# Three-layer compressed interaction network with linear read-out, batch 512

A Trainium2 kernel in raw Bass, and a series of changes to it. Each change is traced through the code, then its result is given.

The kernel folds the last two layers and the read-out weights into one set of quadratic weights, so that each output is a constant plus a sum, over features and the 16 inner positions, of `c1` times `q`, both quadratic forms in the inputs. The 8192 columns are handled in 8 units of 1024, each cut into 7 chunks of paired products: the vector engine forms a chunk in `xb_z`, the scalar engine rounds it into `z_high`, and the vector engine puts the remainder into `z_low`. The tensor engine multiplies each chunk by the first weights into `c1_ps` and, `LAG` chunks later, by the folded weights into `q_ps`. The folded weights are made at the start: five d groups pass from `d_ps` to `w2_d`, are stored to `d_dram`, and are gathered back by DMA. Each engine runs its own program, and explicit semaphores order everything between them.

## The reference

~~~python
import numpy as np
import jax
import jax.numpy as jnp
def _softmax(x, axis=-1):
    return jax.nn.softmax(x, axis=axis)
def _gelu(x):
    return jax.nn.gelu(x, approximate=True)
def _silu(x):
    return jax.nn.silu(x)
def _sigmoid(x):
    return jax.nn.sigmoid(x)
def _layernorm(x, axis=-1, eps=1e-05):
    m = jnp.mean(x, axis=axis, keepdims=True)
    v = jnp.var(x, axis=axis, keepdims=True)
    return (x - m) / jnp.sqrt(v + eps)
def _scatter_add(tgt, idx, src, axis=0):
    return tgt.at[idx].add(src)
def _segment_sum(src, seg, n):
    return jax.ops.segment_sum(src, seg, n)
kernel_name = 'mk_rec_standalone_d1_rec_r8_704400'
def setup_inputs(seed: int=0):
    np.random.seed(seed)
    _w = jnp.asarray
    def _rec_inputs():
        import jax
        import jax.numpy as jnp
        _rk = jax.random.key(seed)
        r_inputs = -0.00103678 + 1.00048 * jax.random.normal(jax.random.fold_in(_rk, 1), (512, 40, 16), jnp.float32)
        return r_inputs
    r_inputs = _rec_inputs()
    def _L0_rec_setup():
        import jax, jax.numpy as jnp
        import numpy as np
        B, M, D = (256, 40, 16)
        UNITS = [100, 100, 100]
        W_SCALE = 0.05
        key = jax.random.key(seed)
        ks = jax.random.split(key, 6)
        inputs = jax.random.normal(ks[0], (B, M, D), dtype=jnp.float32)
        W0 = jax.random.normal(ks[1], (M, M, UNITS[0]), dtype=jnp.float32) * W_SCALE
        W1 = jax.random.normal(ks[2], (M, UNITS[0], UNITS[1]), dtype=jnp.float32) * W_SCALE
        W2 = jax.random.normal(ks[3], (M, UNITS[1], UNITS[2]), dtype=jnp.float32) * W_SCALE
        b0 = jnp.zeros((UNITS[0],), dtype=jnp.float32)
        b1 = jnp.zeros((UNITS[1],), dtype=jnp.float32)
        b2 = jnp.zeros((UNITS[2],), dtype=jnp.float32)
        lin_w = jax.random.normal(ks[4], (sum(UNITS), 1), dtype=jnp.float32) * W_SCALE
        lin_b = jnp.zeros((1,), dtype=jnp.float32)
        return {'inputs': inputs, 'W0': W0, 'W1': W1, 'W2': W2, 'b0': b0, 'b1': b1, 'b2': b2, 'lin_w': lin_w, 'lin_b': lin_b}
    _L0_rec_all = _L0_rec_setup()
    _L0_rec_in = {k: v for k, v in _L0_rec_all.items() if k in ('W0', 'W1', 'W2', 'b0', 'b1', 'b2', 'lin_w', 'lin_b')}
    del _L0_rec_all
    return {'r_inputs': r_inputs, 'L0_rec_W0': _L0_rec_in['W0'], 'L0_rec_W1': _L0_rec_in['W1'], 'L0_rec_W2': _L0_rec_in['W2'], 'L0_rec_b0': _L0_rec_in['b0'], 'L0_rec_b1': _L0_rec_in['b1'], 'L0_rec_b2': _L0_rec_in['b2'], 'L0_rec_lin_w': _L0_rec_in['lin_w'], 'L0_rec_lin_b': _L0_rec_in['lin_b']}
def reference(r_inputs, L0_rec_W0, L0_rec_W1, L0_rec_W2, L0_rec_b0, L0_rec_b1, L0_rec_b2, L0_rec_lin_w, L0_rec_lin_b):
    import jax
    import jax.numpy as jnp
    def _L0_rec_ref(inputs, W0, W1, W2, b0, b1, b2, lin_w, lin_b):
        import jax, jax.numpy as jnp
        import numpy as np
        B, M, D = (256, 40, 16)
        UNITS = [100, 100, 100]
        W_SCALE = 0.05
        Ws = [W0, W1, W2]
        bs = [b0, b1, b2]
        base = inputs
        curr = base
        logit = []
        for Wk, bk in zip(Ws, bs):
            z = jnp.einsum('bid,bjd->bdij', base, curr)
            curr = jnp.einsum('bdij,ijh->bhd', z, Wk) + bk[None, :, None]
            logit.append(curr)
        pooled = jnp.sum(jnp.concatenate(logit, axis=1), axis=-1)
        out = pooled @ lin_w + lin_b
        return out
    y = _L0_rec_ref(r_inputs, L0_rec_W0, L0_rec_W1, L0_rec_W2, L0_rec_b0, L0_rec_b1, L0_rec_b2, L0_rec_lin_w, L0_rec_lin_b)
    return y
_drawn_inputs = setup_inputs
def setup_inputs(seed=0):
    import zlib
    import numpy as np
    out = dict(_drawn_inputs(seed))
    spreads = {'L0_rec_b0': (0.0, 0.1), 'L0_rec_b1': (0.0, 0.292), 'L0_rec_b2': (0.0, 0.294)}
    factors = {}
    for name, (base, spread) in spreads.items():
        noise = np.random.default_rng([zlib.crc32(name.encode()), seed]).standard_normal(out[name].shape)
        drawn = base * np.exp(spread * noise) if base else spread * noise
        out[name] = jnp.asarray(drawn.astype(out[name].dtype))
    for name, factor in factors.items():
        out[name] = (out[name] * factor).astype(out[name].dtype)
    return out
~~~

## The kernel

This version passes the check below.

~~~python
from contextlib import ExitStack
import concourse.bass as bass
from concourse import mybir
B, M, D = 512, 40, 16
H = 100
F = M + 1
J = H + 1
T = 3
C = (F // 2 + 1) // T
P = F + 1
K = T * P
U = D // 2
N = 2 * B
NCH = U * C
SLOTS = 2 * C
LAG = 8
BODY = 2 * C
PRODUCT_AT = 20
C1_AT = 3 * C - LAG
VP = 4
VK = M // VP
VW = 1024
QT = 32
CONST_ROW = M // 4
GI = 5
LOWER = F // 2 + 1
UPPER = F - LOWER
NG = 5
GW = 1024
LAST = (F - 2 * GI * (NG - 1)) * J
W1_CUTS = (0, 1, 2, 3, NG)
DR = 64
LEFT = 2 * (C - 1)
RIGHT = P + T - 1 + C - 1 - F
DW = LEFT + F + RIGHT
DS = 6
WC_CUTS = (0, 1, 3, C)
WQ_CUTS = (0, 2, C)
PREP_CUTS = (0, 2, 4, C)
PREP_AT = (10, 12)
GATHER_AT = 8
GATHER = [(side, t, piece) for piece in range(len(WQ_CUTS) - 1) for t in range(T) for side in range(2)]
LOW_AT = 64
SW = 128 + C - 1
WARM = 20
E_AT = 0
Z_AT = E_AT + DR
ROW_AT = Z_AT + 2 * QT - 1
HOT_AT = ROW_AT + J
B2_AT = HOT_AT + QT
LB_AT = B2_AT + 1
SEL_AT = LB_AT + 1
SMALL = SEL_AT + SW
def build(nc, xa, xw, w0_pairs, w1x, w2h, small, out):
    fp32, f32r = mybir.dt.float32, mybir.dt.float32r
    ALU, ACT = mybir.AluOpType, mybir.ActivationFunctionType
    with ExitStack() as ctx:
        def sb(name, shape, dt=fp32):
            return ctx.enter_context(nc.sbuf_tensor(name, shape, dt))
        def sem(name):
            return ctx.enter_context(nc.semaphore(name))
        z_high = sb("z_high", [128, SLOTS, N], f32r)
        z_low = sb("z_low", [128, SLOTS, N], f32r)
        xb_z = sb("xb_z", [128, C, N])
        x_a = sb("x_a", [128, 2, N])
        wc_high = sb("wc_high", [128, C * J], f32r)
        wc_low = sb("wc_low", [128, C * J], f32r)
        wq_high = sb("wq_high", [128, C * J], f32r)
        wq_low = sb("wq_low", [128, C * J], f32r)
        pair_sb = sb("pair_sb", [128, 2 * C * J])
        w2_d = sb("w2_d", [128, VP * VW])
        w1_post = sb("w1_post", [128, (NG - 1) * GW + LAST])
        small_sb = sb("small_sb", [128, SMALL])
        select_r = sb("select_r", [K, SW], f32r)
        v_rows = sb("v_rows", [128, J])
        v_sb = sb("v_sb", [J, DR])
        const_sb = sb("const_sb", [1, 1])
        ones = sb("ones", [J, 1])
        warm_sb = sb("warm_sb", [128, B], mybir.dt.bfloat16)
        acc = sb("acc", [J, N])
        out_sb = sb("out_sb", [1, B])
        spread = small_sb[:, E_AT:E_AT + DR]
        lw3 = small_sb[0:H, Z_AT + QT - 1:Z_AT + QT]
        lw2_row = small_sb[0:H, ROW_AT:ROW_AT + J]
        lw2_hot = small_sb[0:H, HOT_AT:HOT_AT + QT]
        b2 = small_sb[0:H, B2_AT:B2_AT + 1]
        linb = small_sb[0:1, LB_AT:LB_AT + 1]
        select_sb = small_sb[0:K, SEL_AT:SEL_AT + SW]
        w0_sides = pair_sb.ap().rearrange("p (c s j) -> p c s j", s=2, j=J)
        q_sides = pair_sb.ap().rearrange("p (s n) -> p s n", s=2)
        x_split = z_high[:, SLOTS - 1, :]
        c1_sb = [w1_post[0:J, i * N:(i + 1) * N] for i in range(2)]
        prod = w1_post[0:J, 2 * N:3 * N]
        c1_ps = [ctx.enter_context(nc.psum_tensor(f"c1_ps{i}", [128, N], fp32)) for i in range(2)]
        q_ps = [ctx.enter_context(nc.psum_tensor(f"q_ps{i}", [128, N], fp32)) for i in range(2)]
        sel_ps = (q_ps[0], c1_ps[1])
        warm_ps = q_ps[1][:, 0:B]
        v_ps = q_ps[1][:, 0:J]
        vt_ps = q_ps[1][0:J, B:B + DR]
        const_ps = q_ps[1][0:1, N - 1:N]
        d_ps = [q_ps[1][:, i * B:i * B + GI * J] for i in range(2)]
        out_ps = c1_ps[0][0:1, 0:B]
        d_dram = nc.dram_tensor("d_dram", [DR, DW * J], fp32, kind="Internal")
        xb_loaded = [sem(f"xb_loaded{c}") for c in range(C)]
        xa_loaded = [sem(f"xa_loaded{i}") for i in range(2)]
        w0_loaded = [sem(f"w0_loaded{i}") for i in range(len(WC_CUTS) - 1)]
        w1_loaded = [sem(f"w1_loaded{i}") for i in range(len(W1_CUTS) - 1)]
        w2_loaded = [sem(f"w2_loaded{i}") for i in range(VP)]
        small_loaded, selected = sem("small_loaded"), sem("selected")
        d_stored, d_stored_pool = sem("d_stored"), sem("d_stored_pool")
        dpair_loaded = [sem(f"dpair_loaded{i}") for i in range(len(WQ_CUTS) - 1)]
        out_stored = sem("out_stored")
        v_multiplied, v_rows_copied = sem("v_multiplied"), sem("v_rows_copied")
        v_turned, v_copied = sem("v_turned"), sem("v_copied")
        const_done = sem("const_done")
        const_copied, select_rounded = sem("const_copied"), sem("select_rounded")
        dgroup_done, dgroup_copied = sem("dgroup_done"), sem("dgroup_copied")
        wc_sums, wc_highs, wc_ready = sem("wc_sums"), sem("wc_highs"), sem("wc_ready")
        wq_sums, wq_highs, wq_ready = sem("wq_sums"), sem("wq_highs"), sem("wq_ready")
        last_sums, last_highs, last_ready = sem("last_sums"), sem("last_highs"), sem("last_ready")
        filled, equals_cleared = sem("filled"), sem("equals_cleared")
        z_done, high_done, low_done = sem("z_done"), sem("high_done"), sem("low_done")
        c1_done, c1_psum_free, c1_copied = sem("c1_done"), sem("c1_psum_free"), sem("c1_copied")
        z_slots_free, q_psum_free = sem("z_slots_free"), sem("q_psum_free")
        xa_high, xa_split = sem("xa_high"), sem("xa_split")
        acc_done = sem("acc_done")
        last_q_done = sem("last_q_done")
        last_done, total_done, out_ready = sem("last_done"), sem("total_done"), sem("out_ready")
        block = ctx.enter_context(nc.Block())
        def gather_d(eng, side, t, piece):
            c0 = max(WQ_CUTS[piece], 1 if side == 1 and t == 0 else 0)
            c1 = WQ_CUTS[piece + 1]
            a, b = LEFT - (C - 1) * t, LEFT + t + c0
            row, column, c_step = (a, b, 1) if side == 0 else (b, a, DW)
            src = bass.AP(tensor=d_dram, offset=(row * DW + column) * J,
                          ap=[[(DW + 1) * J, P], [c_step * J, c1 - c0], [1, J]])
            eng.dma_start(q_sides[P * t:P * (t + 1), side, c0 * J:c1 * J].rearrange("p (c j) -> p c j", j=J), src
                         ).then_inc(dpair_loaded[piece], 16)
        def store_d(eng, upper, column, first, n, stored, rows=(0, DR)):
            r0, r1 = rows
            eng.dma_start(d_dram[r0:r1, column * J:(column + n) * J],
                         w2_d[DR * upper + r0:DR * upper + r1, first * J:(first + n) * J]).then_inc(stored, 16)
        def chunks(tile, c0, c1):
            return tile[0:K, c0 * J:c1 * J].rearrange("p (c j) -> p c j", j=J)
        @block.sync
        def _(sp):
            def load_xa(u, par):
                sp.dma_start(x_a[:, par, :], xa[:, bass.ds(u * N, N)]).then_inc(xa_loaded[par], 16)
            def load_xb(u, c):
                sp.dma_start(xb_z[:, c, :], xw[c:c + 128, bass.ds(u * N, N)]).then_inc(xb_loaded[c], 16)
            def load_w0(i):
                cols = slice(WC_CUTS[i] * 2 * J, WC_CUTS[i + 1] * 2 * J)
                sp.dma_start(pair_sb[:, cols], w0_pairs[:, cols]).then_inc(w0_loaded[i], 16)
            def load_w2(i):
                cols = slice(i * VW, (i + 1) * VW)
                sp.dma_start(w2_d[:, cols], w2h[:, cols]).then_inc(w2_loaded[i], 16)
            def load_w1(i):
                cols = slice(W1_CUTS[i] * GW, min(W1_CUTS[i + 1] * GW, (NG - 1) * GW + LAST))
                sp.dma_start(w1_post[:, cols], w1x[:, cols]).then_inc(w1_loaded[i], 16)
            load_xa(0, 0)
            load_xb(0, 0)
            load_w0(0)
            sp.dma_start(small_sb[:, :], small).then_inc(small_loaded, 16)
            for i in range(1, len(WC_CUTS) - 1):
                load_w0(i)
            for i in range(VP):
                load_w2(i)
            for i in range(len(W1_CUTS) - 1):
                load_w1(i)
            load_xa(1, 1)
            for c in range(2):
                sp.wait_ge(low_done, c + 1)
                load_xb(1, c)
            sp.wait_ge(dgroup_copied, 2)
            store_d(sp, 0, LEFT, 0, 2 * GI, d_stored)
            store_d(sp, 1, LEFT + LOWER, 0, 2 * GI, d_stored)
            store_d(sp, 0, LEFT + F, 0, RIGHT, d_stored, (32, DR))
            sp.wait_ge(dgroup_copied, 4)
            store_d(sp, 0, LEFT + 2 * GI, 2 * GI, 2 * GI, d_stored)
            store_d(sp, 1, LEFT + LOWER + 2 * GI, 2 * GI, 2 * GI, d_stored)
            sp.wait_ge(dgroup_copied, NG)
            store_d(sp, 0, LEFT + 4 * GI, 4 * GI, LOWER - 4 * GI, d_stored)
            sp.wait_ge(equals_cleared, 1)
            sp.wait_ge(d_stored, 16 * DS)
            sp.wait_ge(d_stored_pool, 16)
            for side, t, piece in GATHER:
                if piece == 1 and (side, t) == (0, 0):
                    sp.wait_ge(low_done, 3)
                    load_xb(1, 2)
                if side == 0 or piece > 0:
                    gather_d(sp, side, t, piece)
            for c in range(3, C):
                sp.wait_ge(low_done, c + 1)
                load_xb(1, c)
            with sp.Fori(0, U // 2 - 1) as it:
                for par in range(2):
                    u = it * 2 + (2 + par)
                    sp.wait_ge(z_done, (it * 2 + (1 + par)) * C)
                    load_xa(u, par)
                    for c in range(C):
                        sp.wait_ge(low_done, (it * 2 + (1 + par)) * C + (c + 1))
                        load_xb(u, c)
            sp.wait_ge(out_ready, 1)
            sp.dma_start(out, out_sb[:, :]).then_inc(out_stored, 16)
            sp.wait_ge(out_stored, 16)
        @block.vector
        def _(dve):
            def form(it, m):
                u, c = divmod(m, C)
                dve.wait_ge(xa_loaded[u % 2], it * 16 + 16 * (u // 2 + 1))
                if 0 < m < C:
                    dve.wait_ge(selected, m)
                    x_b = sel_ps[m % 2][0:K, :]
                else:
                    dve.wait_ge(xb_loaded[c], it * 32 + 16 * (u if c > 0 else u + 1))
                    x_b = xb_z[0:K, c, :]
                nc.vector.tensor_tensor(xb_z[0:K, c, :], x_a[0:K, u % 2, :], x_b, ALU.mult).then_inc(z_done, 1)
            def split(it, m):
                c = m % C
                dve.wait_ge(high_done, it * BODY + (m + 1))
                dve.wait_ge(z_slots_free, it * BODY + (m + 1))
                nc.vector.tensor_tensor(z_low[0:K, m % SLOTS, :], xb_z[0:K, c, :],
                                        z_high[0:K, m % SLOTS, :].bitcast(fp32), ALU.subtract).then_inc(low_done, 1)
            def product(it, u):
                dve.wait_ge(z_slots_free, it * BODY + (SLOTS + C * (u + 1)))
                dve.wait_ge(c1_copied, it * 2 + (u + 1))
                dve.wait_ge(acc_done, it * 2 + (u + 1))
                nc.vector.tensor_tensor(prod, q_ps[u % 2][0:J, :], c1_sb[u % 2], ALU.mult).then_inc(q_psum_free, 1)
                dve.wait_ge(q_psum_free, it * 2 + (u + 3))
                nc.vector.tensor_tensor(acc[:, :], acc[:, :], prod, ALU.add).then_inc(acc_done, 1)
            def last_product(cols):
                nc.vector.tensor_tensor(prod[:, cols], q_ps[1][0:J, cols], c1_sb[1][:, cols],
                                        ALU.mult).then_inc(last_done, 1)
            def split_x():
                dve.wait_ge(xa_high, 1)
                nc.vector.tensor_tensor(x_split[LOW_AT:K], x_a[LOW_AT:K, 0, :], x_split[LOW_AT:K].bitcast(fp32),
                                        ALU.subtract).then_inc(xa_split, 1)
            def first_weights(i):
                cols = slice(PREP_CUTS[i] * J, PREP_CUTS[i + 1] * J)
                dve.wait_ge(dpair_loaded[i], 16 * sum(g[2] == i for g in GATHER))
                nc.vector.tensor_tensor(q_sides[0:K, 0, cols], q_sides[0:K, 0, cols], q_sides[0:K, 1, cols],
                                        ALU.add).then_inc(wq_sums, 1)
                dve.wait_ge(wq_sums, i + 1)
                nc.vector.tensor_copy(wq_high[0:K, cols], q_sides[0:K, 0, cols]).then_inc(wq_highs, 1)
                dve.wait_ge(wq_highs, i + 1)
                nc.vector.tensor_tensor(wq_low[0:K, cols], q_sides[0:K, 0, cols], wq_high[0:K, cols].bitcast(fp32),
                                        ALU.subtract).then_inc(wq_ready, 1)
            def products(it, m0):
                for m in range(m0, m0 + BODY):
                    form(it, m)
                    if m == 0:
                        split_x()
                        split(it, 0)
                    if m >= PRODUCT_AT and (m - PRODUCT_AT) % C == 0:
                        product(it, (m - PRODUCT_AT) // C)
                    if m > 1:
                        split(it, m - 1)
                    if m in PREP_AT:
                        first_weights(PREP_AT.index(m))
            products(0, 0)
            with dve.Fori(0, NCH // BODY - 1) as it:
                products(it, BODY)
            split(0, NCH - 1)
            product(0, U - 2)
            dve.wait_ge(acc_done, U)
            nc.vector.tensor_tensor(acc[:, 0:B], acc[:, 0:B], acc[:, B:N], ALU.add).then_inc(acc_done, 1)
            dve.wait_ge(c1_copied, U)
            dve.wait_ge(last_q_done, 1)
            last_product(slice(0, B))
            dve.wait_ge(last_done, 1)
            dve.wait_ge(acc_done, U + 1)
            nc.vector.tensor_tensor(acc[:, 0:B], acc[:, 0:B], prod[:, 0:B], ALU.add).then_inc(acc_done, 1)
            dve.wait_ge(last_q_done, 2)
            last_product(slice(B, B + B // 2))
            last_product(slice(B + B // 2, N))
        @block.scalar
        def _(act):
            def round_high(it, m):
                act.wait_ge(z_done, it * BODY + (m + 1))
                act.wait_ge(z_slots_free, it * BODY + (m + 1))
                nc.scalar.activation(z_high[0:K, m % SLOTS, :], xb_z[0:K, m % C, :], ACT.Copy).then_inc(high_done, 1)
            def copy_c1(it, u):
                act.wait_ge(c1_done, it * 2 + (u + 1))
                if u >= 1:
                    act.wait_ge(q_psum_free, it * 2 + (u + 1))
                nc.scalar.activation(c1_sb[u % 2], c1_ps[u % 2][0:J, :], ACT.Copy).then_inc(c1_copied, 1)
                act.wait_ge(c1_copied, it * 2 + (u + 1))
                act.sem_inc(c1_psum_free, 1)
            def copy_d(g):
                rows, n = (2 * DR, GI * J) if g < NG - 1 else (DR, J)
                act.wait_ge(dgroup_done, g + 1)
                nc.scalar.activation(w2_d[0:rows, g * GI * J:g * GI * J + n], d_ps[g % 2][0:rows, 0:n],
                                     ACT.Copy).then_inc(dgroup_copied, 1)
            act.wait_ge(xa_loaded[0], 16)
            nc.scalar.activation(x_split[0:K], x_a[0:K, 0, :], ACT.Copy).then_inc(xa_high, 1)
            round_high(0, 0)
            act.wait_ge(small_loaded, 16)
            nc.scalar.activation(select_r[:, :], select_sb, ACT.Copy).then_inc(select_rounded, 1)
            for i in range(len(WC_CUTS) - 1):
                act.wait_ge(wc_sums, i + 1)
                nc.scalar.activation(chunks(wc_high, WC_CUTS[i], WC_CUTS[i + 1]),
                                     w0_sides[0:K, WC_CUTS[i]:WC_CUTS[i + 1], 0, :], ACT.Copy).then_inc(wc_highs, 1)
            round_high(0, 1)
            round_high(0, 2)
            act.wait_ge(v_multiplied, 1)
            nc.scalar.activation(v_rows[:, :], v_ps, ACT.Copy).then_inc(v_rows_copied, 1)
            act.wait_ge(const_done, 1)
            act.wait_ge(v_turned, 1)
            nc.scalar.activation(v_sb[:, :], vt_ps, ACT.Copy).then_inc(v_copied, 1)
            nc.scalar.activation(const_sb[:, :], const_ps, ACT.Identity, bias=linb,
                                 scale=float(D)).then_inc(const_copied, 1)
            round_high(0, 3)
            copy_d(0)
            copy_d(1)
            round_high(0, 4)
            copy_d(2)
            copy_d(3)
            copy_d(4)
            act.wait_ge(dgroup_copied, NG)
            for m in range(5, BODY):
                if m == GATHER_AT:
                    act.wait_ge(equals_cleared, 1)
                    act.wait_ge(d_stored, 16 * DS)
                    act.wait_ge(d_stored_pool, 16)
                    for t in range(T):
                        gather_d(act, 1, t, 0)
                if m == C:
                    act.wait_ge(z_done, C)
                    act.sem_inc(q_psum_free, 2)
                    act.sem_inc(c1_psum_free, 2)
                if m == C1_AT:
                    copy_c1(0, 0)
                round_high(0, m)
            with act.Fori(0, NCH // BODY - 1) as it:
                for m in range(BODY, 2 * BODY):
                    if (m - C1_AT) % C == 0:
                        copy_c1(it, (m - C1_AT) // C)
                    round_high(it, m)
            copy_c1(0, U - 1)
            act.wait_ge(total_done, 1)
            nc.scalar.activation(out_sb[:, :], out_ps, ACT.Identity, bias=const_sb[0:1, 0:1]).then_inc(out_ready, 1)
        @block.gpsimd
        def _(pool):
            nc.gpsimd.memset(ones[:, :], 1.0)
            nc.gpsimd.memset(warm_sb[:, :], 0.0).then_inc(filled, 1)
            nc.gpsimd.memset(acc[:, :], 0.0).then_inc(acc_done, 1)
            nc.gpsimd.sem_inc(z_slots_free, SLOTS)
            for i in range(len(WC_CUTS)):
                if i < len(WC_CUTS) - 1:
                    side = w0_sides[0:K, WC_CUTS[i]:WC_CUTS[i + 1], :, :]
                    pool.wait_ge(w0_loaded[i], 16)
                    nc.gpsimd.tensor_tensor(side[:, :, 0, :], side[:, :, 0, :], side[:, :, 1, :],
                                            ALU.add).then_inc(wc_sums, 1)
                if i > 0:
                    c0, c1 = WC_CUTS[i - 1], WC_CUTS[i]
                    pool.wait_ge(wc_highs, i)
                    nc.gpsimd.tensor_tensor(chunks(wc_low, c0, c1), w0_sides[0:K, c0:c1, 0, :],
                                            chunks(wc_high, c0, c1).bitcast(fp32), ALU.subtract).then_inc(wc_ready, 1)
            pool.wait_ge(wc_ready, len(WC_CUTS) - 1)
            nc.gpsimd.memset(q_sides[0:P, 1, 0:J], 0.0).then_inc(equals_cleared, 1)
            pool.wait_ge(equals_cleared, 1)
            pool.wait_ge(dgroup_copied, 4)
            store_d(pool, 1, 0, UPPER - LEFT, LEFT, d_stored_pool, (0, 32))
            cols = slice(PREP_CUTS[2] * J, PREP_CUTS[3] * J)
            pool.wait_ge(dpair_loaded[1], 16 * sum(g[2] == 1 for g in GATHER))
            nc.gpsimd.tensor_tensor(q_sides[0:K, 0, cols], q_sides[0:K, 0, cols], q_sides[0:K, 1, cols],
                                    ALU.add).then_inc(last_sums, 1)
            pool.wait_ge(last_sums, 1)
            nc.gpsimd.tensor_copy(wq_high[0:K, cols], q_sides[0:K, 0, cols]).then_inc(last_highs, 1)
            pool.wait_ge(last_highs, 1)
            nc.gpsimd.tensor_tensor(wq_low[0:K, cols], q_sides[0:K, 0, cols], wq_high[0:K, cols].bitcast(fp32),
                                    ALU.subtract).then_inc(last_ready, 1)
        @block.tensor
        def _(pe):
            def chunk_products(ps, high, low, m):
                c, slot = m % C, m % SLOTS
                for k, (w, z) in enumerate(((high, z_high), (low, z_high), (high, z_low))):
                    for h in range(2):
                        last = nc.tensor.matmul(ps[0:J, h * B:(h + 1) * B], w[0:K, c * J:(c + 1) * J],
                                                z[0:K, slot, h * B:(h + 1) * B],
                                                start=(c == 0 and k == 0), stop=(c == C - 1 and k == 2))
                return last
            def last_q(m, cols):
                c, slot = m % C, m % SLOTS
                for k, (w, z) in enumerate(((wq_high, z_high), (wq_low, z_high), (wq_high, z_low))):
                    last = nc.tensor.matmul(q_ps[1][0:J, cols], w[0:K, c * J:(c + 1) * J], z[0:K, slot, cols],
                                            start=False, stop=(c == C - 1 and k == 2))
                return last
            def c1_chunk(it, m):
                u, c = divmod(m, C)
                if m in WC_CUTS[:-1]:
                    pe.wait_ge(wc_ready, WC_CUTS.index(m) + 1)
                pe.wait_ge(high_done, it * BODY + (m + 1))
                pe.wait_ge(low_done, it * BODY + (m + 1))
                if c == 0 and u >= 1:
                    pe.wait_ge(c1_psum_free, it * 2 + (u + 1))
                last = chunk_products(c1_ps[u % 2], wc_high, wc_low, m)
                if c == C - 1:
                    last.then_inc(c1_done, 1)
            def q_chunk(it, m):
                u, c = divmod(m, C)
                if m in PREP_CUTS[:2]:
                    pe.wait_ge(wq_ready, PREP_CUTS.index(m) + 1)
                if m == PREP_CUTS[2]:
                    pe.wait_ge(last_ready, 1)
                if c == 0:
                    pe.wait_ge(q_psum_free, it * 2 + (u + 1))
                chunk_products(q_ps[u % 2], wq_high, wq_low, m).then_inc(z_slots_free, 1)
            def select_xb(m):
                if m == 1:
                    pe.wait_ge(select_rounded, 1)
                    pe.wait_ge(xa_split, 1)
                if m > 2:
                    pe.wait_ge(z_done, m - 1)
                for h in range(2):
                    cols = slice(h * B, (h + 1) * B)
                    last = nc.tensor.matmul(sel_ps[m % 2][:, cols], select_r[:, m:m + 128], x_split[0:K, cols],
                                            start=True, stop=True)
                last.then_inc(selected, 1)
            def constant():
                nc.tensor.matmul(const_ps, lw3, b2, start=True, stop=True).then_inc(const_done, 1)
            def warm():
                nc.tensor.matmul(warm_ps, warm_sb[:, 0:128], warm_sb[:, :], start=True, stop=True)
            def v_piece(i):
                if i == 0:
                    nc.tensor.matmul(v_ps[0:QT, :], lw2_hot, lw2_row, start=True, stop=False)
                pe.wait_ge(w2_loaded[i], 16)
                first = i * (VW - VK * J)
                for k in range(i * VK, (i + 1) * VK):
                    n, tile = divmod(k, 4)
                    last = nc.tensor.matmul(v_ps[QT * tile:QT * (tile + 1), :],
                                            small_sb[0:H, Z_AT + QT - 1 - n:Z_AT + 2 * QT - 1 - n],
                                            w2_d[0:H, first + k * J:first + (k + 1) * J],
                                            start=(n == 0 and tile > 0), stop=(n == M // 4 - 1))
                if i == VP - 1:
                    last.then_inc(v_multiplied, 1)
            def turn_v():
                pe.wait_ge(v_rows_copied, 1)
                nc.tensor.matmul(vt_ps, v_rows[:, :], spread, start=True, stop=True).then_inc(v_turned, 1)
            def d_group(g):
                if g == 0:
                    pe.wait_ge(v_copied, 1)
                if g == 1:
                    pe.wait_ge(const_copied, 1)
                if g in W1_CUTS:
                    pe.wait_ge(w1_loaded[W1_CUTS.index(g)], 16)
                if g >= 2:
                    pe.wait_ge(dgroup_copied, g - 1)
                n = (GI if g < NG - 1 else 1) * J
                first = g * GW
                last = nc.tensor.matmul(d_ps[g % 2][0:DR, 0:n], v_sb[:, :], w1_post[0:J, first:first + n],
                                        start=True, stop=True)
                if g < NG - 1:
                    last = nc.tensor.matmul(d_ps[g % 2][DR:2 * DR, 0:n], v_sb[:, :],
                                            w1_post[0:J, first + n:first + 2 * n], start=True, stop=True)
                last.then_inc(dgroup_done, 1)
            pe.wait_ge(filled, 1)
            for _ in range(WARM):
                warm()
            select_xb(1)
            select_xb(2)
            v_piece(0)
            c1_chunk(0, 0)
            select_xb(3)
            v_piece(1)
            select_xb(4)
            v_piece(2)
            v_piece(3)
            constant()
            select_xb(5)
            turn_v()
            d_group(0)
            d_group(1)
            select_xb(6)
            d_group(2)
            d_group(3)
            d_group(4)
            for m in range(1, LAG):
                c1_chunk(0, m)
            whole = (NCH - LAG) // BODY
            with pe.Fori(0, whole) as it:
                for m in range(LAG, LAG + BODY):
                    q_chunk(it, m - LAG)
                    c1_chunk(it, m)
            for m in range(LAG + whole * BODY, NCH):
                q_chunk(0, m - LAG)
                c1_chunk(0, m)
            for m in range(NCH - LAG, NCH - 2):
                q_chunk(0, m)
            for h in range(2):
                last_q(NCH - 2, slice(h * B, (h + 1) * B))
                last_q(NCH - 1, slice(h * B, (h + 1) * B)).then_inc(last_q_done, 1)
            pe.wait_ge(acc_done, U + 2)
            pe.wait_ge(c1_psum_free, U + 2)
            nc.tensor.matmul(out_ps, ones[:, :], acc[:, 0:B], start=True, stop=False)
            for i in range(2):
                pe.wait_ge(last_done, i + 2)
                last = nc.tensor.matmul(out_ps[:, i * B // 2:(i + 1) * B // 2], ones[:, :],
                                        prod[:, B + i * B // 2:B + (i + 1) * B // 2], start=False, stop=(i == 1))
            last.then_inc(total_done, 1)
def kernel(r_inputs, L0_rec_W0, L0_rec_W1, L0_rec_W2, L0_rec_b0, L0_rec_b1, L0_rec_b2, L0_rec_lin_w, L0_rec_lin_b):
    import numpy as np
    import concourse.bacc as bacc
    from concourse.bass_utils import run_bass_kernel_spmd
    x, w0, w1, w2, b0, b1, b2, lw, lb = (np.asarray(a) for a in (
        r_inputs, L0_rec_W0, L0_rec_W1, L0_rec_W2, L0_rec_b0, L0_rec_b1, L0_rec_b2, L0_rec_lin_w, L0_rec_lin_b))
    f = x.dtype
    xt = np.ones((F, D * B), f)
    xt[:M] = x.transpose(1, 2, 0).reshape(M, D * B)
    r = np.arange(K)
    t, p = r // P, r % P
    real = p < F
    a = (p - (C - 1) * t) % F
    xa = np.zeros((128, D * B), f)
    xa[:K][real] = xt[a[real]]
    xw = np.ascontiguousarray(xt[np.arange(SW) % F])
    full = np.zeros((F, F, J), f)
    full[:M, :M, :H] = w0
    full[M, M, :H] = b0
    full[M, M, H] = 1
    w0_pairs = np.zeros((128, C, 2, J), f)
    for c in range(C):
        b = (r + c) % F
        w0_pairs[:K, c, 0] = full[a, b]
        w0_pairs[:K, c, 1] = full[b, a]
    w0_pairs[:P, 0, 1] = 0
    w0_pairs[:K][~real] = 0
    w1f = np.zeros((128, F, J), f)
    w1f[:H, :M, :H] = w1.transpose(2, 0, 1)
    w1f[:H, M, H] = b1
    w1f[H, M, :H] = lw[:H, 0]
    w1x = np.zeros((128, (NG - 1) * GW + LAST), f)
    for g in range(NG):
        groups = [np.arange(g * GI, min((g + 1) * GI, LOWER)), np.arange(LOWER + g * GI, min(LOWER + (g + 1) * GI, F))]
        part = w1f[:, np.concatenate(groups)].reshape(128, -1)
        w1x[:, g * GW:g * GW + part.shape[1]] = part
    w2h = np.zeros((128, VP, VW), f)
    w2j = np.zeros((H, M, J), f)
    w2j[:, :, :H] = w2.transpose(2, 0, 1)
    w2h[:H, :, :VK * J] = w2j.reshape(H, VP, VK * J)
    small = np.zeros((128, SMALL), f)
    feature = (np.arange(DR) - LEFT) % F
    home = np.where(feature < M, QT * (feature % 4) + feature // 4, CONST_ROW)
    small[home, E_AT + np.arange(DR)] = 1
    small[:H, Z_AT + QT - 1] = lw[2 * H:, 0]
    small[0, ROW_AT:ROW_AT + H] = lw[H:2 * H, 0]
    small[0, ROW_AT + H] = 1
    small[0, HOT_AT + CONST_ROW] = 1
    small[:H, B2_AT] = b2
    small[0, LB_AT] = lb[0]
    for first in (0, 2 * P):
        small[first:first + F, SEL_AT:] = a[first:first + F, None] == np.arange(SW) % F
    arrays = {
        "xa": xa, "xw": xw, "w0_pairs": w0_pairs.reshape(128, 2 * C * J), "w1x": w1x,
        "w2h": w2h.reshape(128, VP * VW), "small": small,
    }
    nc = bacc.Bacc("TRN2", target_bir_lowering=False, num_devices=1)
    args = {n: nc.dram_tensor(n, v.shape, mybir.dt.from_np(v.dtype), kind="ExternalInput").ap()
            for n, v in arrays.items()}
    out = nc.dram_tensor("out", (1, B), mybir.dt.float32, kind="ExternalOutput").ap()
    build(nc, out=out, **args)
    r = run_bass_kernel_spmd(nc, [arrays], core_ids=[0])
    return r.results[0]["out"].reshape(B, 1)
~~~

## The check

Each version is built for the chip and then run in the instruction-level simulator with its race detector on. The run must end, and the outputs must be finite and agree with the reference within bounds. A version can fail by a data race (a PSUM bank conflict among them), a semaphore race, a deadlock, NaN or inf, wrong values, a read of memory that it has not written, or a refusal by the build. The simulator fills memory that was never written with NaN and refuses most reads of bytes that still belong to an earlier tile.

## Change 1, to the kernel above

~~~diff
--- before.py
+++ after.py
@@ -115,6 +115,7 @@
         const_done = sem("const_done")
         const_copied, select_rounded = sem("const_copied"), sem("select_rounded")
         dgroup_done, dgroup_copied = sem("dgroup_done"), sem("dgroup_copied")
+        dgroup_copied_pool = sem("dgroup_copied_pool")
         wc_sums, wc_highs, wc_ready = sem("wc_sums"), sem("wc_highs"), sem("wc_ready")
         wq_sums, wq_highs, wq_ready = sem("wq_sums"), sem("wq_highs"), sem("wq_ready")
         last_sums, last_highs, last_ready = sem("last_sums"), sem("last_highs"), sem("last_ready")
@@ -171,14 +172,16 @@
             for c in range(2):
                 sp.wait_ge(low_done, c + 1)
                 load_xb(1, c)
-            sp.wait_ge(dgroup_copied, 2)
+            sp.wait_ge(dgroup_copied, 1)
+            sp.wait_ge(dgroup_copied_pool, 1)
             store_d(sp, 0, LEFT, 0, 2 * GI, d_stored)
             store_d(sp, 1, LEFT + LOWER, 0, 2 * GI, d_stored)
             store_d(sp, 0, LEFT + F, 0, RIGHT, d_stored, (32, DR))
-            sp.wait_ge(dgroup_copied, 4)
+            sp.wait_ge(dgroup_copied, 2)
+            sp.wait_ge(dgroup_copied_pool, 2)
             store_d(sp, 0, LEFT + 2 * GI, 2 * GI, 2 * GI, d_stored)
             store_d(sp, 1, LEFT + LOWER + 2 * GI, 2 * GI, 2 * GI, d_stored)
-            sp.wait_ge(dgroup_copied, NG)
+            sp.wait_ge(dgroup_copied, 3)
             store_d(sp, 0, LEFT + 4 * GI, 4 * GI, LOWER - 4 * GI, d_stored)
             sp.wait_ge(equals_cleared, 1)
             sp.wait_ge(d_stored, 16 * DS)
@@ -311,12 +314,11 @@
                                  scale=float(D)).then_inc(const_copied, 1)
             round_high(0, 3)
             copy_d(0)
-            copy_d(1)
             round_high(0, 4)
             copy_d(2)
-            copy_d(3)
             copy_d(4)
-            act.wait_ge(dgroup_copied, NG)
+            act.wait_ge(dgroup_copied, 3)
+            act.wait_ge(dgroup_copied_pool, 2)
             for m in range(5, BODY):
                 if m == GATHER_AT:
                     act.wait_ge(equals_cleared, 1)
@@ -359,7 +361,11 @@
             pool.wait_ge(wc_ready, len(WC_CUTS) - 1)
             nc.gpsimd.memset(q_sides[0:P, 1, 0:J], 0.0).then_inc(equals_cleared, 1)
             pool.wait_ge(equals_cleared, 1)
-            pool.wait_ge(dgroup_copied, 4)
+            for g in (1, 3):
+                pool.wait_ge(dgroup_done, g + 1)
+                nc.gpsimd.tensor_copy(w2_d[:, g * GI * J:(g + 1) * GI * J], d_ps[1]).then_inc(dgroup_copied_pool, 1)
+            pool.wait_ge(dgroup_copied, 2)
+            pool.wait_ge(dgroup_copied_pool, 2)
             store_d(pool, 1, 0, UPPER - LEFT, LEFT, d_stored_pool, (0, 32))
             cols = slice(PREP_CUTS[2] * J, PREP_CUTS[3] * J)
             pool.wait_ge(dpair_loaded[1], 16 * sum(g[2] == 1 for g in GATHER))
@@ -444,8 +450,10 @@
                     pe.wait_ge(const_copied, 1)
                 if g in W1_CUTS:
                     pe.wait_ge(w1_loaded[W1_CUTS.index(g)], 16)
-                if g >= 2:
-                    pe.wait_ge(dgroup_copied, g - 1)
+                if g in (2, 4):
+                    pe.wait_ge(dgroup_copied, g // 2)
+                if g == 3:
+                    pe.wait_ge(dgroup_copied_pool, 1)
                 n = (GI if g < NG - 1 else 1) * J
                 first = g * GW
                 last = nc.tensor.matmul(d_ps[g % 2][0:DR, 0:n], v_sb[:, :], w1_post[0:J, first:first + n],
~~~

The copies of the second and fourth d groups from `d_ps[1]` to `w2_d` move from the scalar engine to `nc.gpsimd.tensor_copy`, counted by a new semaphore `dgroup_copied_pool`. Two things are to be checked: whether each wait on `dgroup_copied` and `dgroup_copied_pool` covers the groups that its store or `d_group` depends on, and whether both operands of the moved copy lie in memory that its engine can access.

Groups 0, 2 and 4 stay on the scalar engine, so `dgroup_copied` reads 1, 2 and 3 after them; groups 1 and 3 raise `dgroup_copied_pool` to 1 and 2. The first three SP stores read groups 0 and 1 behind 1 and 1. The next two read groups 2 and 3 behind 2 and 2, and the single block of group 4 waits for `dgroup_copied` at 3. The GPSIMD store reads blocks 8 to 19, groups 1 to 3, behind 2 and 2. `d_group(2)` and `d_group(4)` reuse `d_ps[0]` behind counts 1 and 2, and `d_group(3)` reuses `d_ps[1]` behind pool count 1. Every wait covers its groups.

The copy writes `w2_d`, which `sb` allocates in SBUF. It reads `d_ps[1]`, which is columns 512 to 1016 of `q_ps[1]`, and `q_ps` comes from `nc.psum_tensor`. The Trainium skill's page "PSUM — Partial Sum Buffer" states that GpSimd can neither read nor write PSUM and that the compiler rejects such an operand. The `nc.gpsimd.tensor_copy` on `d_ps[1]` is therefore refused at build, before any semaphore counts.

Verdict: the build refuses it.

Result: the version was refused by the build.

~~~text
ValueError: I-721 (InstTensorCopy): ins[0], tensor 'q_ps1', is in PSUM, which the Pool engine (nc.gpsimd) cannot read or write, and the compiler refuses it. Issue this instruction on nc.vector or nc.scalar, or give it a tensor in SBUF
  line 569, in kernel: build(nc, out=out, **args)
  line 344, in build: @block.gpsimd
  line 366, in _: nc.gpsimd.tensor_copy(w2_d[:, g * GI * J:(g + 1) * GI * J], d_ps[1]).then_inc(dgroup_copied_pool, 1)
~~~

## Change 2, to the kernel above

~~~diff
--- before.py
+++ after.py
@@ -115,6 +115,7 @@
         const_done = sem("const_done")
         const_copied, select_rounded = sem("const_copied"), sem("select_rounded")
         dgroup_done, dgroup_copied = sem("dgroup_done"), sem("dgroup_copied")
+        dgroup_copied_dve = sem("dgroup_copied_dve")
         wc_sums, wc_highs, wc_ready = sem("wc_sums"), sem("wc_highs"), sem("wc_ready")
         wq_sums, wq_highs, wq_ready = sem("wq_sums"), sem("wq_highs"), sem("wq_ready")
         last_sums, last_highs, last_ready = sem("last_sums"), sem("last_highs"), sem("last_ready")
@@ -171,14 +172,16 @@
             for c in range(2):
                 sp.wait_ge(low_done, c + 1)
                 load_xb(1, c)
-            sp.wait_ge(dgroup_copied, 2)
+            sp.wait_ge(dgroup_copied, 1)
+            sp.wait_ge(dgroup_copied_dve, 1)
             store_d(sp, 0, LEFT, 0, 2 * GI, d_stored)
             store_d(sp, 1, LEFT + LOWER, 0, 2 * GI, d_stored)
             store_d(sp, 0, LEFT + F, 0, RIGHT, d_stored, (32, DR))
-            sp.wait_ge(dgroup_copied, 4)
+            sp.wait_ge(dgroup_copied, 2)
+            sp.wait_ge(dgroup_copied_dve, 2)
             store_d(sp, 0, LEFT + 2 * GI, 2 * GI, 2 * GI, d_stored)
             store_d(sp, 1, LEFT + LOWER + 2 * GI, 2 * GI, 2 * GI, d_stored)
-            sp.wait_ge(dgroup_copied, NG)
+            sp.wait_ge(dgroup_copied, 3)
             store_d(sp, 0, LEFT + 4 * GI, 4 * GI, LOWER - 4 * GI, d_stored)
             sp.wait_ge(equals_cleared, 1)
             sp.wait_ge(d_stored, 16 * DS)
@@ -235,6 +238,9 @@
                 dve.wait_ge(xa_high, 1)
                 nc.vector.tensor_tensor(x_split[LOW_AT:K], x_a[LOW_AT:K, 0, :], x_split[LOW_AT:K].bitcast(fp32),
                                         ALU.subtract).then_inc(xa_split, 1)
+            def copy_d(g):
+                dve.wait_ge(dgroup_done, g + 1)
+                nc.vector.tensor_copy(w2_d[:, g * GI * J:(g + 1) * GI * J], d_ps[g % 2]).then_inc(dgroup_copied_dve, 1)
             def first_weights(i):
                 cols = slice(PREP_CUTS[i] * J, PREP_CUTS[i + 1] * J)
                 dve.wait_ge(dpair_loaded[i], 16 * sum(g[2] == i for g in GATHER))
@@ -247,7 +253,11 @@
                                         ALU.subtract).then_inc(wq_ready, 1)
             def products(it, m0):
                 for m in range(m0, m0 + BODY):
+                    if m == 5:
+                        copy_d(1)
                     form(it, m)
+                    if m == 5:
+                        copy_d(3)
                     if m == 0:
                         split_x()
                         split(it, 0)
@@ -311,12 +321,11 @@
                                  scale=float(D)).then_inc(const_copied, 1)
             round_high(0, 3)
             copy_d(0)
-            copy_d(1)
             round_high(0, 4)
             copy_d(2)
-            copy_d(3)
             copy_d(4)
-            act.wait_ge(dgroup_copied, NG)
+            act.wait_ge(dgroup_copied, 3)
+            act.wait_ge(dgroup_copied_dve, 2)
             for m in range(5, BODY):
                 if m == GATHER_AT:
                     act.wait_ge(equals_cleared, 1)
@@ -359,7 +368,8 @@
             pool.wait_ge(wc_ready, len(WC_CUTS) - 1)
             nc.gpsimd.memset(q_sides[0:P, 1, 0:J], 0.0).then_inc(equals_cleared, 1)
             pool.wait_ge(equals_cleared, 1)
-            pool.wait_ge(dgroup_copied, 4)
+            pool.wait_ge(dgroup_copied, 2)
+            pool.wait_ge(dgroup_copied_dve, 2)
             store_d(pool, 1, 0, UPPER - LEFT, LEFT, d_stored_pool, (0, 32))
             cols = slice(PREP_CUTS[2] * J, PREP_CUTS[3] * J)
             pool.wait_ge(dpair_loaded[1], 16 * sum(g[2] == 1 for g in GATHER))
@@ -444,8 +454,10 @@
                     pe.wait_ge(const_copied, 1)
                 if g in W1_CUTS:
                     pe.wait_ge(w1_loaded[W1_CUTS.index(g)], 16)
-                if g >= 2:
-                    pe.wait_ge(dgroup_copied, g - 1)
+                if g in (2, 4):
+                    pe.wait_ge(dgroup_copied, g // 2)
+                if g == 3:
+                    pe.wait_ge(dgroup_copied_dve, 1)
                 n = (GI if g < NG - 1 else 1) * J
                 first = g * GW
                 last = nc.tensor.matmul(d_ps[g % 2][0:DR, 0:n], v_sb[:, :], w1_post[0:J, first:first + n],
~~~

The copies of d groups 1 and 3 into `w2_d` move from the scalar engine to the vector engine, around `form(it, 5)`, and count on a new semaphore `dgroup_copied_dve`. Two things are to be checked: whether the tensor engine can reach `d_group(1)` and `d_group(3)` without work queued behind `copy_d` on the vector engine, and whether the new counts cover every group that `store_d` reads.

On the vector engine `copy_d(1)` stands behind `form(0, 4)` and `split(0, 3)`, and `copy_d(3)` behind `form(0, 5)`. Ahead of `d_group(1)` the tensor engine's furthest demand on forms is `select_xb(5)`, which waits for `z_done` at 4; `const_copied` comes from the scalar engine after `round_high(0, 2)`. `form(0, 5)` needs `selected` at 5, issued ahead of `turn_v()`. Before `d_group(3)` come `select_xb(6)`, with `z_done` at 5, `d_group(2)`, with `copy_d(0)`, and `dgroup_copied_dve` at 1, which is `copy_d(1)`. Nothing here is queued behind the copy that needs it. In the loop m runs from 14, so neither copy repeats.

`d_group(3)` waits for `dgroup_copied_dve` at 1, so 1 means group 1 and 2 means groups 1 and 3. The scalar engine's counts 1, 2 and 3 mean groups 0, 2 and 4. SP reads groups 0 and 1 behind 1 and 1, groups 2 and 3 behind 2 and 2, and group 4 behind 3; GPSIMD reads groups 1 to 3 behind 2 and 2. The scalar engine also waits for 3 and 2 before it raises `q_psum_free`, so `q_ps[1]` is not overwritten early.

Verdict: it passes the check.

Result: the version passed the check.

## Change 3, on top of change 2

~~~diff
--- before.py
+++ after.py
@@ -37,8 +37,8 @@
 WC_CUTS = (0, 1, 3, C)
 WQ_CUTS = (0, 2, C)
 PREP_CUTS = (0, 2, 4, C)
-PREP_AT = (10, 12)
-GATHER_AT = 8
+PREP_AT = (7, 9)
+GATHER_AT = 7
 GATHER = [(side, t, piece) for piece in range(len(WQ_CUTS) - 1) for t in range(T) for side in range(2)]
 LOW_AT = 64
 SW = 128 + C - 1
@@ -169,9 +169,6 @@
             for i in range(len(W1_CUTS) - 1):
                 load_w1(i)
             load_xa(1, 1)
-            for c in range(2):
-                sp.wait_ge(low_done, c + 1)
-                load_xb(1, c)
             sp.wait_ge(dgroup_copied, 1)
             sp.wait_ge(dgroup_copied_dve, 1)
             store_d(sp, 0, LEFT, 0, 2 * GI, d_stored)
@@ -188,11 +185,14 @@
             sp.wait_ge(d_stored_pool, 16)
             for side, t, piece in GATHER:
                 if piece == 1 and (side, t) == (0, 0):
-                    sp.wait_ge(low_done, 3)
-                    load_xb(1, 2)
+                    sp.wait_ge(low_done, 1)
+                    load_xb(1, 0)
+                if piece == 1 and (side, t) == (1, 1):
+                    sp.wait_ge(low_done, 2)
+                    load_xb(1, 1)
                 if side == 0 or piece > 0:
                     gather_d(sp, side, t, piece)
-            for c in range(3, C):
+            for c in range(2, C):
                 sp.wait_ge(low_done, c + 1)
                 load_xb(1, c)
             with sp.Fori(0, U // 2 - 1) as it:
@@ -255,6 +255,8 @@
                 for m in range(m0, m0 + BODY):
                     if m == 5:
                         copy_d(1)
+                    if m == C:
+                        split(it, C - 1)
                     form(it, m)
                     if m == 5:
                         copy_d(3)
@@ -263,10 +265,13 @@
                         split(it, 0)
                     if m >= PRODUCT_AT and (m - PRODUCT_AT) % C == 0:
                         product(it, (m - PRODUCT_AT) // C)
-                    if m > 1:
+                    if m == PREP_AT[0]:
+                        first_weights(0)
+                        split(it, C)
+                    elif m > 1 and m != C + 1:
                         split(it, m - 1)
-                    if m in PREP_AT:
-                        first_weights(PREP_AT.index(m))
+                    if m == PREP_AT[1]:
+                        first_weights(1)
             products(0, 0)
             with dve.Fori(0, NCH // BODY - 1) as it:
                 products(it, BODY)
~~~

The gathers and `first_weights` move earlier, the first `load_xb(1, c)` calls move behind the `d_dram` stores, and the vector engine's splits around `m == C` are reordered. Two things are to be checked: whether `load_xb(1, 0)` can be issued without anything queued behind `form(it, C)`, and whether each chunk is split once and in order, so that `low_done` counts name the right chunk.

`form(0, 7)` waits for `xb_loaded[0]` at 32; `load_xb(0, 0)` gives 16 and `load_xb(1, 0)` the rest. On SP that load follows the stores, `equals_cleared`, three gathers and `low_done` at 1. GPSIMD raises `equals_cleared` after `wc_ready` at 3, which needs only weight roundings ahead of `round_high(0, 1)`. The stores need `dgroup_copied` at 3 and `dgroup_copied_dve` at 2; the vector copies stand at `m == 5` and `split(it, 0)` at `m == 0`, all ahead of `form(0, 7)`. Behind it, `first_weights(0)` needs 96 on `dpair_loaded[0]`: three gathers from SP, and three from the scalar engine that wait only for stores and `equals_cleared`, ahead of `round_high(0, 7)`. `first_weights(1)` needs six SP gathers, held by `low_done` at 2 at most.

Chunks 0 to 5 are split for m up to 6, chunk 6 in front of `form(0, 7)`, and chunk 7 behind `first_weights(0)`. Nothing is split at `m == 8`; chunks 8 to 12 follow at m 9 to 13. `split(it, 6)` needs `high_done` at 7, and `round_high(0, 6)` precedes the scalar engine's store waits. The loop's m starts at 14, so its splits continue from 13, and `split(0, NCH - 1)` ends them. `low_done` at c + 1 therefore names chunk c, and each load overwrites a chunk already split.

Verdict: it passes the check.

Result: the version passed the check.
